# A change to a kernel

A Trainium2 kernel in Tile for eight cores. Each change is traced through the code before it is run; then its result is given, and at the end why.

## The inputs

From the reference program:

~~~python
kernel_name = 'mk_prb_d1_jaxref_r8_953e90'
~~~

The reference program's inputs, by name, type and shape, before any split over the cores:

~~~text
L0_attn_x: bfloat16 [8, 512, 128]
L0_attn_Wq: bfloat16 [128, 128]
L0_attn_bq: bfloat16 [128]
L0_attn_Wk: bfloat16 [128, 128]
L0_attn_bk: bfloat16 [128]
L0_attn_Wv: bfloat16 [128, 128]
L0_attn_bv: bfloat16 [128]
L0_attn_Wpos: bfloat16 [128, 128]
L0_attn_Wf: bfloat16 [128, 128]
L0_attn_bf: bfloat16 [128]
L0_attn_u: bfloat16 [16, 8]
L0_attn_v: bfloat16 [16, 8]
L0_attn_gamma: bfloat16 [128]
L0_attn_beta: bfloat16 [128]
L0_ffn_W13: bfloat16 [8, 128, 688]
L0_ffn_W2: bfloat16 [8, 344, 128]
L0_ffn_Wr: bfloat16 [128, 8]
~~~

## The kernel

This version passes the check below.

~~~python
import math
import ml_dtypes
import numpy as np
from concourse import mybir
BF = mybir.dt.bfloat16
F32 = mybir.dt.float32
A = mybir.AluOpType
AF = mybir.ActivationFunctionType
AX = mybir.AxisListType
S, D, H, HD, E, F = 512, 128, 16, 8, 8, 344
EPS = 1e-5
SCALE = 1.0 / math.sqrt(128.0)
N1 = 2
def input_shard_spec():
    return {"L0_attn_x": (("core_a", "core_b", "hbm"), None, None)}
def _tables():
    w = 1.0 / 10000.0 ** (np.arange(0.0, D, 2.0) / D)
    w2 = np.concatenate([w, w])[:, None]
    m = np.arange(S)[None, :]
    c_tab = np.cos((S - 1 - m) * w2)
    s_tab = np.sin((S - 1 - m) * w2)
    def pe(pos):
        return np.concatenate([np.sin(pos * w[:, None]), np.cos(pos * w[:, None])], 0)
    sel = np.zeros((128, 4, 144))
    for s in range(4):
        for b in range(4):
            h = 4 * b + s
            for c in range(8):
                sel[32 * b + c, s, 8 * h + c] = 1
            sel[32 * b + 8, s, 128 + h] = 1
    keep = np.ones((128, 64))
    keep[127, 48:] = 0
    p = np.arange(128)[:, None]
    c = np.arange(128)[None, :]
    mask_u = (p >= c).astype(np.float32)
    slot = np.concatenate([((p // 8) % 4 == s) for s in range(4)] + [(p // 8 == h) for h in range(16)], 1)
    iota = np.tile(np.arange(8.0), (128, 4))
    parts = dict(
        ident=np.eye(128), slot=slot, iota=iota,
        c0=c_tab[:, :256], s0=s_tab[:, :256], c1=c_tab[:, 256:], s1=s_tab[:, 256:],
        pl=pe(m), pu=pe(m - S), mu=mask_u, keep=keep, sel=sel.reshape(128, -1),
    )
    off, at = {}, 0
    for k, v in parts.items():
        off[k] = (at, at + v.shape[1])
        at += v.shape[1]
    return np.concatenate(list(parts.values()), 1).astype(ml_dtypes.bfloat16), off
def kernel(tc, ins, outs):
    nc = tc.nc
    out = outs[0]
    g = {k.replace("L0_", "").replace("attn_", "").replace("ffn_", ""): v for k, v in ins.items()}
    consts, off = _tables()
    cd = nc.inline_tensor(consts, name="k_consts")
    early = off["c0"][0]
    with tc.sbuf_pool(name="sb", bufs=1) as sb, tc.sbuf_pool(name="wk", bufs=3) as wk, tc.sbuf_pool(
        name="ep", bufs=8
    ) as ep, tc.psum_pool(name="ps", bufs=1) as ps:
        def bank(tag, dt=F32, n=512):
            return ps.tile([128, n], dt, tag=tag, bufs=6 if tag == "sc" else 1, name=tag)
        dmy = sb.tile([128, 2], F32, name="dmy")
        nc.vector.memset(dmy[:], 1.0)
        nc.scalar.activation(out=dmy[:, 1:2], in_=dmy[:, 0:1], func=AF.Sqrt)
        rows = sb.tile([8, 128], BF, name="rows")
        nc.vector.memset(rows[:], 0.0)
        rows2 = sb.tile([2, 128], BF, name="rows2")
        ones = sb.tile([128, 512], BF, name="ones")
        nc.vector.memset(ones[:], 1.0)
        x = sb.tile([128, 4, 128], BF, name="x")
        nc.sync.dma_start(out=x[:], in_=g["x"][0, :, :].rearrange("(p t) d -> p t d", t=4))
        ct = sb.tile([128, consts.shape[1]], BF, name="ct")
        nc.scalar.dma_start(out=ct[:, 0:early], in_=cd[:, 0:early])
        wr = sb.tile([128, 8], BF, name="wr")
        wqkv = sb.tile([128, 3, 128], BF, name="wqkv")
        w13 = sb.tile([128, E, 2 * F], BF, name="w13")
        wpos = sb.tile([128, 128], BF, name="wpos")
        wpv = g["Wpos"].rearrange("(w two) c -> two w c", two=2)
        w2 = sb.tile([128, E, 3, 128], BF, name="w2")
        wf = sb.tile([128, 128], BF, name="wf")
        def row(t, i, n, eng):
            src = g[n]
            src = src[:, :].flatten() if len(src.shape) == 2 else src[:]
            eng.dma_start(out=t[i : i + 1, :], in_=src.rearrange("(a b) -> a b", a=1))
        nc.scalar.dma_start(out=wqkv[:, 0, :], in_=g["Wq"][:, :])
        for i, n in enumerate(("bq", "u", "v", "gamma", "beta")):
            row(rows, i, n, nc.sync)
        nc.scalar.dma_start(out=wr[:], in_=g["Wr"][:, :])
        nc.sync.dma_start(out=wpos[0:64, :], in_=wpv[0, :, :])
        nc.sync.dma_start(out=wpos[64:128, :], in_=wpv[1, :, :])
        nc.sync.dma_start(out=ct[:, early : off["pl"][0]], in_=cd[:, early : off["pl"][0]])
        nc.sync.dma_start(out=w13[:, 0:1, :], in_=g["W13"][0:1, :, :].rearrange("e p f -> p e f"))
        nc.sync.dma_start(out=wqkv[:, 1, :], in_=g["Wk"][:, :])
        nc.sync.dma_start(out=wqkv[:, 2, :], in_=g["Wv"][:, :])
        nc.sync.dma_start(out=w13[:, 1:N1, :], in_=g["W13"][1:N1, :, :].rearrange("e p f -> p e f"))
        for e0, e1 in ((0, N1), (N1, E)):
            for k in range(3):
                n = 128 if k < 2 else 88
                nc.sync.dma_start(
                    out=w2[0:n, e0:e1, k, :],
                    in_=g["W2"][e0:e1, 128 * k : 128 * k + n, :].rearrange("e p d -> p e d"),
                )
            if e0 == 0:
                nc.sync.dma_start(out=ct[:, off["pl"][0] :], in_=cd[:, off["pl"][0] :])
                for i, n in enumerate(("bv", "bf")):
                    row(rows2, i, n, nc.sync)
                nc.sync.dma_start(out=wf[:], in_=g["Wf"][:, :])
        nc.sync.dma_start(out=w13[:, N1:E, :], in_=g["W13"][N1:E, :, :].rearrange("e p f -> p e f"))
        def c_(k):
            return ct[:, off[k][0] : off[k][1]]
        ident = c_("ident")
        slot0 = off["slot"][0]
        pl, pu = c_("pl"), c_("pu")
        muu = c_("mu").bitcast(mybir.dt.uint16)
        va_ = sb.tile([128, 4, 16, 32], BF, name="vaug")
        nc.gpsimd.memset(va_[:], 0.0)
        nc.gpsimd.memset(va_[:, :, :, 8:9], 1.0)
        rp = sb.tile([128, 16, 513], BF, name="rp")
        nc.gpsimd.memset(rp[:, :, 512:513], 0.0)
        zT = sb.tile([128, 513], BF, name="zT")
        nc.gpsimd.memset(zT[:, 512:513], 0.0)
        st = sb.tile([128, 4, 6], F32, name="st")
        mv = sb.tile([128, 4, 2], F32, name="mv")
        for t in range(4):
            nc.vector.bn_stats(st[:, t, :], x[:, t, :])
        for t in range(4):
            nc.vector.bn_aggr(mv[:, t, :], st[:, t, :])
        va = sb.tile([128, 2, 4], F32, name="va")
        nc.vector.tensor_scalar(out=va[:, 0, :], in0=mv[:, :, 1], scalar1=EPS, scalar2=None, op0=A.add)
        nc.vector.tensor_scalar(
            out=va[:, 1, :], in0=mv[:, :, 1], scalar1=1.0 + EPS, scalar2=EPS * EPS, op0=A.mult, op1=A.add
        )
        rstd = sb.tile([128, 2, 4], F32, name="rstd")
        nc.scalar.activation(out=va[:], in_=va[:], func=AF.Sqrt)
        nc.scalar.activation(out=dmy[:, 1:2], in_=va[:, 0, 0:1], func=AF.Silu)
        nc.vector.reciprocal(rstd[:], va[:])
        xn = sb.tile([128, 4, 128], BF, name="xn")
        z = sb.tile([128, 4, 128], BF, name="z")
        for dst, i in ((z, 1), (xn, 0)):
            for t in range(4):
                nc.vector.tensor_scalar(
                    out=dst[:, t, :], in0=x[:, t, :], scalar1=mv[:, t, 0:1], scalar2=rstd[:, i, t : t + 1],
                    op0=A.subtract, op1=A.mult,
                )
        xT = sb.tile([128, 512], BF, name="xT")
        xnT = sb.tile([128, 512], BF, name="xnT")
        def transposed(src, tag):
            p = ps.tile([128, 512], BF, tag=tag, bufs=6 if tag == "sc" else 1, name="tp")
            for t in range(4):
                nc.tensor.transpose(p[:, 128 * t : 128 * t + 128], src[:, t, :], ident)
            return p
        lg = bank("ud")
        def p_logits():
            for t in range(4):
                nc.tensor.matmul(
                    lg[:, 8 * t : 8 * t + 8], lhsT=xT[:, 128 * t : 128 * t + 128], rhs=wr[:], start=True, stop=True
                )
            nc.tensor.matmul(lg[:, 32:40], lhsT=ones[:, 0:128], rhs=wr[:], start=True, stop=True)
        col = sb.tile([128, 8], F32, name="col")
        col2 = sb.tile([128, 2], F32, name="col2")
        betac = sb.tile([128, 1], BF, name="betac")
        wg = sb.tile([128, 3, 128], BF, name="wg")
        bias = sb.tile([128, 2], F32, name="bias")
        tmpb = sb.tile([128, 1], F32, name="tmpb")
        bvt = sb.tile([128, 1], BF, name="bvt")
        dg = sb.tile([128, 3, 128], BF, name="dg")
        wpt = sb.tile([128, 256], BF, name="wpt")
        wps = sb.tile([128, 16, 256], BF, name="wps")
        zb = sb.tile([128, 1], F32, name="zb")
        zb16 = sb.tile([128, 1], BF, name="zb16")
        kb16 = sb.tile([128, 1], BF, name="kb16")
        kb = sb.tile([128, 1], F32, name="kb")
        qu = sb.tile([128, 512], BF, name="qu")
        qv = sb.tile([128, 512], BF, name="qv")
        kmat = sb.tile([128, 512], BF, name="kmat")
        km = sb.tile([128, 4, 512], BF, name="km")
        qss = sb.tile([128, 512], F32, name="qss")
        sdg = sb.tile([128, 64], F32, name="sdg")
        vss = sb.tile([128, 512], BF, name="vss")
        z4 = zT[:, 0:512].rearrange("k (p t) -> k t p", t=4)
        z41 = zT[:, 1:513].rearrange("k (p t) -> k t p", t=4)
        def p_z():
            nc.scalar.activation(
                out=z4, in_=transposed(z, "sc")[:].rearrange("k (t p) -> k t p", t=4), func=AF.Identity, accum_out=zb[:]
            )
            nc.vector.tensor_scalar(out=zb16[:], in0=zb[:], scalar1=-1.0 / S, scalar2=None, op0=A.mult)
        def p_cols():
            cp = ps.tile([128, 8], BF, tag="sc", bufs=6, name="cp")
            nc.tensor.transpose(cp[:], rows[:], ident[0:8, 0:8])
            nc.vector.tensor_copy(out=col[:], in_=cp[:])
            nc.vector.tensor_copy(out=betac[:], in_=col[:, 4:5])
            nc.vector.tensor_scalar(out=wg[:, 0, :], in0=wqkv[:, 0, :], scalar1=col[:, 3:4], scalar2=None, op0=A.mult)
            bp = bank("sc")
            nc.tensor.matmul(bp[:, 0:1], lhsT=wqkv[:, 0, :], rhs=betac[:], start=True, stop=True)
            nc.vector.tensor_tensor(out=tmpb[:], in0=bp[:, 0:1], in1=col[:, 0:1], op=A.add)
            nc.vector.tensor_scalar(out=bias[:, 0:2], in0=col[:, 1:3], scalar1=tmpb[:], scalar2=None, op0=A.add)
        def p_cols2():
            cp = ps.tile([128, 2], BF, tag="sc", bufs=6, name="cp2")
            nc.tensor.transpose(cp[:], rows2[:], ident[0:2, 0:2])
            nc.vector.tensor_copy(out=col2[:], in_=cp[:])
            bp = bank("sc")
            nc.tensor.matmul(bp[:, 1:2], lhsT=wqkv[:, 2, :], rhs=betac[:], start=True, stop=True)
            nc.vector.tensor_tensor(out=bvt[:], in0=bp[:, 1:2], in1=col2[:, 0:1], op=A.add)
            nc.vector.tensor_scalar(out=dg[:, 1, :], in0=ident, scalar1=col2[:, 1:2], scalar2=None, op0=A.mult)
        def p_wpos():
            wp = ps.tile([128, 128], BF, tag="sc", bufs=6, name="wp")
            nc.tensor.transpose(wp[:], wpos[:], ident)
            nc.vector.tensor_copy(out=wpt[:, 0:128], in_=wp[:])
            nc.vector.tensor_scalar(out=wpt[:, 128:192], in0=wp[:, 64:128], scalar1=-1.0, scalar2=None, op0=A.mult)
            nc.vector.tensor_copy(out=wpt[:, 192:256], in_=wp[:, 0:64])
        def p_wps(h):
            nc.gpsimd.tensor_scalar(
                out=wps[:, h, :], in0=wpt[:], scalar1=ct[:, slot0 + 4 + h : slot0 + 5 + h], scalar2=0.0,
                op0=A.mult, op1=A.add,
            )
        def p_q():
            pr = bank("sc")
            nc.tensor.matmul(pr[:], lhsT=wg[:, 0, :], rhs=zT[:, 0:512], start=True, stop=True)
            nc.scalar.activation(out=qv[:], in_=pr[:], func=AF.Identity, bias=bias[:, 1:2])
            nc.scalar.activation(out=qu[:], in_=pr[:], func=AF.Identity, bias=bias[:, 0:1])
        def p_kb():
            nc.vector.tensor_scalar(out=wg[:, 1:3, :], in0=wqkv[:, 1:3, :], scalar1=col[:, 3:4], scalar2=None, op0=A.mult)
            kp = bank("ud")
            nc.tensor.matmul(kp[:, 0:1], lhsT=wg[:, 1, :], rhs=zb16[:], start=True, stop=True)
            nc.vector.tensor_copy(out=kb16[:], in_=kp[:, 0:1])
            nc.vector.tensor_copy(out=kb[:], in_=kb16[:])
        def p_k():
            pr = bank("sc")
            nc.tensor.matmul(pr[:], lhsT=wg[:, 1, :], rhs=zT[:, 0:512], start=True, stop=True)
            nc.scalar.activation(out=kmat[:], in_=pr[:], func=AF.Identity, bias=kb[:])
        def p_km(s):
            nc.gpsimd.tensor_scalar(
                out=km[:, s, :], in0=kmat[:], scalar1=ct[:, slot0 + s : slot0 + s + 1], scalar2=0.0,
                op0=A.mult, op1=A.add,
            )
        def p_v():
            vp = bank("sc")
            for t in range(4):
                nc.tensor.matmul(
                    vp[:, 128 * t : 128 * t + 128], lhsT=zT[:, 128 * t : 128 * t + 128], rhs=wg[:, 2, :],
                    start=True, stop=True,
                )
            nc.scalar.copy(va_[:, :, :, 0:8], vp[:].rearrange("p (t h d) -> p t h d", t=4, d=8))
        def p_sq():
            nc.vector.tensor_scalar(out=dg[:, 0, :], in0=ident, scalar1=bias[:, 0:1], scalar2=None, op0=A.mult)
            nc.vector.tensor_scalar(out=dg[:, 2, :], in0=ident, scalar1=kb[:], scalar2=None, op0=A.mult)
            qs = bank("rv")
            for t in range(4):
                o = qs[:, 128 * t : 128 * t + 128]
                nc.tensor.matmul(o, lhsT=z4[:, t, :], rhs=wg[:, 0, :], start=True, stop=False)
                nc.tensor.matmul(o, lhsT=ones[:, 0:128], rhs=dg[:, 0, :], start=False, stop=True)
            nc.vector.tensor_copy(out=qss[:], in_=qs[:])
        def p_sk():
            ks = bank("rv")
            for t in range(4):
                nc.tensor.matmul(
                    ks[:, 128 * t : 128 * t + 128], lhsT=z41[:, t, :], rhs=wg[:, 1, :], start=True, stop=False
                )
                nc.tensor.matmul(
                    ks[:, 128 * t : 128 * t + 128], lhsT=ones[:, 0:128], rhs=dg[:, 2, :], start=False, stop=True
                )
            nc.vector.tensor_tensor(out=qss[:], in0=ks[:], in1=qss[:], op=A.mult)
            nc.vector.tensor_reduce(
                out=sdg[:], in_=qss[:].rearrange("p (h d) -> p h d", d=8), axis=AX.X, op=A.add
            )
        def p_sv():
            vs = bank("sc")
            for t in range(4):
                nc.tensor.matmul(
                    vs[:, 128 * t : 128 * t + 128], lhsT=z41[:, t, :], rhs=wg[:, 2, :], start=True, stop=True
                )
            nc.vector.tensor_copy(out=vss[:], in_=vs[:])
        def rotate(h, eng):
            tt = wk.tile([128, 2, 2, 256], BF, name="tt")
            for i in range(2):
                r = bank("sc")
                for k in range(2):
                    nc.tensor.matmul(
                        r[:, 256 * k : 256 * k + 256],
                        lhsT=wps[:, h, 128 * k : 128 * k + 128],
                        rhs=qv[:, 256 * i : 256 * i + 256],
                        start=True,
                        stop=True,
                    )
                nc.vector.tensor_tensor(
                    out=tt[:, i].rearrange("p k c -> p (k c)"),
                    in0=r[:],
                    in1=ct[:, off["c0"][0] + 512 * i : off["c0"][0] + 512 * i + 512],
                    op=A.mult,
                )
            eng.tensor_tensor(
                out=rp[:, h, 0:512].rearrange("p (i c) -> p i c", i=2), in0=tt[:, :, 0, :], in1=tt[:, :, 1, :], op=A.add
            )
        xcs = {}
        def scaled(e, tag):
            cb = ps.tile([128, 2, 512], BF, tag=tag, bufs=6 if tag == "sc" else 1, name="cb")
            for k in range(2):
                for t in range(4):
                    nc.tensor.transpose(
                        cb[:, k, 128 * t : 128 * t + 128], cw[:, t, e + k : e + k + 1].to_broadcast([128, 128]), ident
                    )
            xc = sb.tile([128, 2, 512], BF, name=f"xc{e}")
            nc.vector.tensor_tensor(
                out=xc[:], in0=cb[:],
                in1=xnT[:].rearrange("p (a c) -> p a c", a=1).to_broadcast([128, 2, 512]), op=A.mult,
            )
            xcs[e], xcs[e + 1] = xc[:, 0, :], xc[:, 1, :]
        def hidden1(e, f, t0, nt):
            n = 128 if f < 2 else 88
            c0, c1 = 128 * t0, 128 * (t0 + nt)
            h1 = bank("sc")
            nc.tensor.matmul(
                h1[0:n, 0 : c1 - c0], lhsT=w13[:, e, 128 * f : 128 * f + n], rhs=xnT[:, c0:c1], start=True, stop=True
            )
            sl = wk.tile([128, 512], BF, name="sl", bufs=4)
            nc.scalar.activation(out=sl[0:n, 0 : c1 - c0], in_=h1[0:n, 0 : c1 - c0], func=AF.Silu)
            return sl
        def hidden3(e, f, t0, nt, sl, copy=False):
            n = 128 if f < 2 else 88
            c0, c1 = 128 * t0, 128 * (t0 + nt)
            cn = c1 - c0
            h3 = bank("sc")
            nc.tensor.matmul(
                h3[0:n, 0:cn], lhsT=w13[:, e, F + 128 * f : F + 128 * f + n], rhs=xcs[e][:, c0:c1],
                start=True, stop=True,
            )
            hh = wk.tile([128, 512], BF, name="hh", bufs=4)
            if copy:
                h3s = wk.tile([128, 512], BF, name="h3s")
                nc.scalar.copy(h3s[0:n, 0:cn], h3[0:n, 0:cn])
                h3 = h3s
            nc.vector.tensor_tensor(out=hh[0:n, 0:cn], in0=h3[0:n, 0:cn], in1=sl[0:n, 0:cn], op=A.mult)
            return hh
        def ffn(e0, e1, y, between, depth=2, halves=0):
            todo = [(e, f, 0, 4) for e in range(e0, e1 - halves) for f in range(3)]
            for t0 in (0, 2) if halves else ():
                todo += [(e, f, t0, 2) for e in range(e1 - halves, e1) for f in range(3)]
            put = []
            for i, (e, f, t0, nt) in enumerate(todo):
                put += [(i, t) for t in range(t0, t0 + nt)]
            def where(t):
                return (y[t // 2], t % 2) if halves else (y, t)
            ends = {}
            for i, t in put:
                k = t // 2 if halves else 0
                ends.setdefault(k, [(i, t), None])[1] = (i, t)
            hs = {}
            for i in range(len(todo) + depth):
                if i < len(todo):
                    hs[i] = hidden3(*todo[i], hidden1(*todo[i]))
                j = i - depth
                if j >= 0:
                    e, f, t0, nt = todo[j]
                    n = 128 if f < 2 else 88
                    hh = hs.pop(j)
                    for t in range(t0, t0 + nt):
                        yb_, k = where(t)
                        first, last = ends[t // 2 if halves else 0]
                        nc.tensor.matmul(
                            yb_[:, 128 * k : 128 * k + 128],
                            lhsT=hh[0:n, 128 * (t - t0) : 128 * (t - t0) + 128],
                            rhs=w2[0:n, e, f, :],
                            start=(j, t) == first,
                            stop=(j, t) == last,
                            skip_group_check=True,
                        )
                for fn in between.get(i, ()):
                    fn()
        cw = sb.tile([128, 4, 8], BF, name="cw")
        def p_route():
            swr = sb.tile([128, 8], F32, name="swr")
            nc.vector.tensor_copy(out=swr[:], in_=lg[:, 32:40])
            ms = sb.tile([128, 4, 8], F32, name="ms")
            nc.vector.tensor_tensor(
                out=ms[:],
                in0=mv[:, :, 0:1].to_broadcast([128, 4, 8]),
                in1=swr[:].rearrange("p (a e) -> p a e", a=1).to_broadcast([128, 4, 8]),
                op=A.mult,
            )
            lc = sb.tile([128, 4, 8], F32, name="lc")
            nc.vector.tensor_tensor(
                out=lc[:], in0=lg[:, 0:32].rearrange("p (t e) -> p t e", t=4), in1=ms[:], op=A.subtract
            )
            mx = sb.tile([128, 4, 8], F32, name="mx")
            mi = sb.tile([128, 4, 8], mybir.dt.uint32, name="mi")
            for t in range(4):
                nc.vector.max(mx[:, t, :], lc[:, t, :])
            for t in range(4):
                nc.vector.max_index(mi[:, t, :], mx[:, t, :], lc[:, t, :])
            dl = sb.tile([128, 4], F32, name="dl")
            nc.vector.tensor_tensor(out=dl[:], in0=mx[:, :, 0], in1=mx[:, :, 1], op=A.subtract)
            nc.vector.tensor_tensor(out=dl[:], in0=dl[:], in1=rstd[:, 0, :], op=A.mult)
            th = sb.tile([128, 4], F32, name="th")
            nc.scalar.activation(out=th[:], in_=dl[:], func=AF.Tanh, scale=0.5)
            mif = sb.tile([128, 4, 2], F32, name="mif")
            nc.vector.tensor_copy(out=mif[:], in_=mi[:, :, 0:2])
            cwp = sb.tile([128, 2, 4, 8], F32, name="cwp")
            for k in range(2):
                nc.vector.tensor_tensor(
                    out=cwp[:, k],
                    in0=c_("iota").rearrange("p (t e) -> p t e", t=4),
                    in1=mif[:, :, k : k + 1].to_broadcast([128, 4, 8]),
                    op=A.is_equal,
                )
            w12 = sb.tile([128, 4, 2], F32, name="w12")
            nc.vector.tensor_scalar(out=w12[:, :, 0], in0=th[:], scalar1=0.5, scalar2=0.5, op0=A.mult, op1=A.add)
            nc.vector.tensor_scalar(out=w12[:, :, 1], in0=th[:], scalar1=-0.5, scalar2=0.5, op0=A.mult, op1=A.add)
            for k in range(2):
                nc.vector.tensor_tensor(
                    out=cwp[:, k], in0=cwp[:, k], in1=w12[:, :, k : k + 1].to_broadcast([128, 4, 8]), op=A.mult
                )
            nc.vector.tensor_tensor(out=cw[:], in0=cwp[:, 0], in1=cwp[:, 1], op=A.add)
        def rot_half(h, i, tt, tag):
            r = bank(tag)
            for k in range(2):
                nc.tensor.matmul(
                    r[:, 256 * k : 256 * k + 256],
                    lhsT=wps[:, h, 128 * k : 128 * k + 128],
                    rhs=qv[:, 256 * i : 256 * i + 256],
                    start=True,
                    stop=True,
                )
            nc.vector.tensor_tensor(
                out=tt[:, i].rearrange("p k c -> p (k c)"),
                in0=r[:],
                in1=ct[:, off["c0"][0] + 512 * i : off["c0"][0] + 512 * i + 512],
                op=A.mult,
            )
        avs, es = [], {}
        def values(s):
            av = bank("rv")
            for J in range(4):
                for B in range(4):
                    nc.tensor.matmul(
                        av[32 * B : 32 * B + 32, :],
                        lhsT=va_[:, J, 4 * B + s, :],
                        rhs=es[4 * s + J][:, B, :],
                        start=J == 0,
                        stop=J == 3,
                        tile_position=(0, 32 * B),
                        skip_group_check=True,
                    )
            a = sb.tile([128, 512], BF, name=f"avs{s}")
            nc.vector.tensor_copy(out=a[:], in_=av[:])
            avs.append(a)
        def quad(n, fills):
            s, J = divmod(n, 4)
            scs = []
            ud = bank("ud")
            ee = ep.tile([128, 4, 512], BF, name="ee")
            es[n] = ee
            c0 = max(0, 128 * J - 1)
            c1 = 128 * J + 127
            lo = 1 if J == 0 else 0
            ks = slice(128 * J, 128 * J + 128)
            tt = wk.tile([128, 2, 2, 256], BF, name="tt") if s < 3 else None
            hr = 4 * J + s + 1
            place = {} if s == 3 else {-1: 0, 3: 1}
            if s in (1, 2) and J == 1:
                place = {0: 0, 3: 1}
            if -1 in place:
                rot_half(hr, 0, tt, "sc" if n == 0 else "rv")
            for B in range(4):
                nc.tensor.matmul(
                    ud[:, 128 * B + lo : 128 * B + 128], lhsT=pu[:, ks],
                    rhs=rp[:, 4 * B + s, 128 * J + lo : 128 * J + 128],
                    start=True, stop=True, skip_group_check=True,
                )
            for B in range(4):
                h = 4 * B + s
                sc = bank("sc")
                scs.append(sc)
                if J:
                    nc.tensor.matmul(
                        sc[:, 0:c0], lhsT=pu[:, ks], rhs=rp[:, h, 1 : 128 * J],
                        start=True, stop=False, skip_group_check=True,
                    )
                nc.tensor.matmul(
                    sc[:, c0:512], lhsT=pl[:, ks], rhs=rp[:, h, c0:512],
                    start=J == 0, stop=False, skip_group_check=True,
                )
                nc.vector.copy_predicated(sc[:, c0:c1], muu[:, lo:128], ud[:, 128 * B + lo : 128 * B + 128])
                if B in fills:
                    fills[B]()
                if B in place:
                    rot_half(hr, place[B], tt, "sc" if place[B] else "rv")
            if s < 3:
                (nc.vector if J == 3 else nc.gpsimd).tensor_tensor(
                    out=rp[:, hr, 0:512].rearrange("p (i c) -> p i c", i=2),
                    in0=tt[:, :, 0, :], in1=tt[:, :, 1, :], op=A.add,
                )
            if s and J == 0:
                values(s - 1)
            for B in range(4):
                nc.tensor.matmul(
                    scs[B][:],
                    lhsT=km[32 * B : 32 * B + 32, s, ks],
                    rhs=qu[32 * B : 32 * B + 32, :],
                    start=False,
                    stop=True,
                    tile_position=(32 * B, 0),
                    skip_group_check=True,
                )
            for B in range(4):
                nc.scalar.activation(out=ee[:, B, :], in_=scs[B][:], func=AF.Exp, scale=SCALE)
            nc.gpsimd.affine_select(
                out=ee[:, :, c0:c1], in_=ee[:, :, c0:c1], pattern=[[0, 4], [-1, 128 - lo]],
                compare_op=A.not_equal, fill=0.0, base=-lo, channel_multiplier=1,
            )
        w = sb.tile([128, 4, 16], BF, name="w")
        wv = sb.tile([128, 4, 144], BF, name="wv")
        def p_w():
            nc.scalar.activation(out=w[:].rearrange("p t h -> p (t h)"), in_=sdg[:], func=AF.Exp, scale=SCALE)
            nc.vector.tensor_tensor(
                out=wv[:, :, 128:144], in0=w[:], in1=c_("keep").rearrange("p (t h) -> p t h", t=4), op=A.mult
            )
            nc.vector.tensor_tensor(
                out=wv[:, :, 0:128].rearrange("p t (h d) -> p t h d", d=8),
                in0=vss[:].rearrange("p (t h d) -> p t h d", t=4, d=8),
                in1=wv[:, :, 128:144].rearrange("p t (h a) -> p t h a", a=1).to_broadcast([128, 4, 16, 8]),
                op=A.mult,
            )
        at = sb.tile([128, 4, 128], BF, name="at")
        aT = sb.tile([128, 512], BF, name="aT")
        yb = sb.tile([128, 512], F32, name="yb")
        mines = [sb.tile([128, 256], BF, name=f"mine{i}") for i in range(2)]
        everys = [sb.tile([128, 8, 256], BF, name=f"every{i}") for i in range(2)]
        def p_tk(i):
            tk = bank("rv")
            for k in range(2):
                t = 2 * i + k
                o = tk[:, 144 * k : 144 * k + 144]
                nc.tensor.matmul(o, lhsT=ident, rhs=wv[:, t, :], start=True, stop=False)
                for s in range(4):
                    nc.tensor.matmul(
                        o,
                        lhsT=avs[s][:].rearrange("k (p t) -> k t p", t=4)[:, t, :],
                        rhs=ct[:, off["sel"][0] + 144 * s : off["sel"][0] + 144 * s + 144],
                        start=False,
                        stop=s == 3,
                    )
            tkv = tk[:, 0:288].rearrange("p (t c) -> p t c", t=2)
            rc = sb.tile([128, 2, 16], F32, name=f"rc{i}")
            nc.vector.reciprocal(rc[:], tkv[:, :, 128:144])
            nc.vector.tensor_tensor(
                out=at[:, 2 * i : 2 * i + 2, :].rearrange("p t (h d) -> p t h d", d=8),
                in0=tkv[:, :, 0:128].rearrange("p t (h d) -> p t h d", d=8),
                in1=rc[:].rearrange("p t (h a) -> p t h a", a=1).to_broadcast([128, 2, 16, 8]),
                op=A.mult,
            )
        def p_aT():
            nc.vector.tensor_copy(out=aT[:], in_=transposed(at, "rv")[:])
        def p_out():
            fo = bank("rv")
            for t in range(4):
                o = fo[:, 128 * t : 128 * t + 128]
                nc.tensor.matmul(o, lhsT=aT[:, 128 * t : 128 * t + 128], rhs=wf[:], start=True, stop=True)
            nc.vector.tensor_tensor(out=yb[:], in0=fo[:], in1=ya[:], op=A.add)
        with tc.manual_schedule(engines={mybir.EngineType.PE, mybir.EngineType.Pool}):
            wu = bank("rv")
            for i in range(7):
                nc.tensor.matmul(wu[:], lhsT=ones[:, 0:128], rhs=ones[:], start=True, stop=True)
            nc.scalar.copy(xT[:], transposed(x, "sc")[:])
            p_z()
            nc.vector.tensor_copy(out=xnT[:], in_=transposed(xn, "sc")[:])
            p_cols()
            p_wpos()
            p_wps(0)
            p_logits()
            p_q()
            p_kb()
            p_route()
            rotate(0, nc.vector)
            for h in (4, 8, 12):
                p_wps(h)
            first = [(e, f) for e in range(N1) for f in range(3)]
            sls, hhs = {}, {}
            def g1(i):
                sls[i] = hidden1(*first[i], 0, 4)
            def g3(i):
                hhs[i] = hidden3(*first[i], 0, 4, sls.pop(i), copy=True)
            def gy(i):
                e, f = first[i]
                n = 128 if f < 2 else 88
                hh = hhs.pop(i)
                for t in range(4):
                    nc.tensor.matmul(
                        yp[:, 128 * t : 128 * t + 128], lhsT=hh[0:n, 128 * t : 128 * t + 128], rhs=w2[0:n, e, f, :],
                        start=i == 0 and t == 0, stop=False, skip_group_check=True,
                    )
            g1(0)
            p_k()
            g1(1)
            rotate(4, nc.gpsimd)
            g1(2)
            p_km(0)
            p_wps(1)
            p_wps(5)
            scaled(0, "rv")
            yp = bank("rv")
            g3(0)
            rotate(8, nc.gpsimd)
            g3(1)
            g3(2)
            gy(0)
            g1(3)
            g3(3)
            rotate(12, nc.vector)
            gy(1)
            g1(4)
            g3(4)
            gy(2)
            p_v()
            g1(5)
            nc.scalar.activation(out=dmy[0:88, 1:2], in_=sls[5][0:88, 0:1], func=AF.Exp)
            g3(5)
            gy(3)
            p_cols2()
            ya = sb.tile([128, 512], F32, name="ya")
            def p_ya():
                for t in range(4):
                    o = yp[:, 128 * t : 128 * t + 128]
                    for lhsT, rhs in (
                        (ident, x[:, t, :]),
                        (ones[:, 0:128], dg[:, 1, :]),
                        (bvt[:].to_broadcast([128, 128]), wf[:]),
                    ):
                        nc.tensor.matmul(
                            o, lhsT=lhsT, rhs=rhs, start=False, stop=False, skip_group_check=True
                        )
                nc.scalar.copy(ya[:], yp[:])
            fills = {
                0: {0: lambda: gy(4), 1: lambda: gy(5), 2: p_ya},
                12: {},
                13: {1: p_sq},
                14: {1: p_sk},
                15: {1: lambda: scaled(N1, "rv")},
            }
            for n in range(16):
                if n < 10:
                    p_wps(4 * ((n + 2) % 4) + (n + 2) // 4 + 1)
                if n in (1, 5, 9):
                    p_km(n // 4 + 1)
                quad(n, fills.get(n, {}))
            ys = [bank("ud"), bank("sc")]
            ffn(
                N1, E, ys,
                {
                    0: [p_sv],
                    1: [lambda: scaled(N1 + 2, "rv"), p_w, lambda: values(3)],
                    4: [lambda: p_tk(0)],
                    6: [lambda: p_tk(1)],
                    7: [lambda: scaled(N1 + 4, "rv")],
                    8: [p_aT],
                    10: [p_out],
                },
                halves=2,
            )
        with tc.collective(
            replica_groups=[list(range(8))], shared_outs=[e[:] for e in everys], sems=2
        ) as cc:
            for i in range(2):
                nc.vector.tensor_tensor(
                    out=mines[i][:], in0=ys[i][:, 0:256], in1=yb[:, 256 * i : 256 * i + 256], op=A.add
                )
                cc.remote_dma_broadcast_einops(
                    everys[i][:], mines[i][:], remote_sem=cc.sems[i], repeat="R p f -> S p R f"
                )
            for i in range(2):
                cc.wait_inc(cc.sems[i], 16, acquire=[everys[i][:]])
                for k in range(2):
                    (nc.sync if k else nc.scalar).dma_start(
                        out=out[4 * k : 4 * k + 4, :, :].rearrange("r (p t) d -> p r t d", t=4)[:, :, 2 * i : 2 * i + 2, :],
                        in_=everys[i][:, 4 * k : 4 * k + 4, :].rearrange("p r (t d) -> p r t d", t=2),
                    )
~~~

## The check

Each version is built for the chip and then run in the instruction-level simulator with its race detector on. The run must end, and the outputs must be finite and agree with the reference within bounds. A version can fail by a data race, a semaphore race, a deadlock, NaN or inf, wrong values, a read of memory that it has not written, or a refusal by the build. The simulator fills memory that was never written with NaN and refuses most reads of bytes that still belong to an earlier tile. Tile gives a tile its slot at its first write; tiles of one tag take their slots in the order in which the code first writes them, while other ready work may be reordered; a deadlock over slots is found when the kernel is built.

## Change 1, to the kernel above

~~~diff
--- before.py
+++ after.py
@@ -1,7 +1,7 @@
 import math
 import ml_dtypes
 import numpy as np
-from concourse import mybir
+from concourse import bass, mybir
 BF = mybir.dt.bfloat16
 F32 = mybir.dt.float32
 A = mybir.AluOpType
@@ -10,6 +10,7 @@
 S, D, H, HD, E, F = 512, 128, 16, 8, 8, 344
 EPS = 1e-5
 SCALE = 1.0 / math.sqrt(128.0)
+LO, HI = 1e-26, 1e26
 N1 = 2
 def input_shard_spec():
     return {"L0_attn_x": (("core_a", "core_b", "hbm"), None, None)}
@@ -329,7 +330,7 @@
                 h3 = h3s
             nc.vector.tensor_tensor(out=hh[0:n, 0:cn], in0=h3[0:n, 0:cn], in1=sl[0:n, 0:cn], op=A.mult)
             return hh
-        def ffn(e0, e1, y, between, depth=2, halves=0):
+        def ffn(e0, e1, y, between, depth=2, halves=0, start=0, upto=None, hs=None):
             todo = [(e, f, 0, 4) for e in range(e0, e1 - halves) for f in range(3)]
             for t0 in (0, 2) if halves else ():
                 todo += [(e, f, t0, 2) for e in range(e1 - halves, e1) for f in range(3)]
@@ -342,8 +343,8 @@
             for i, t in put:
                 k = t // 2 if halves else 0
                 ends.setdefault(k, [(i, t), None])[1] = (i, t)
-            hs = {}
-            for i in range(len(todo) + depth):
+            hs = {} if hs is None else hs
+            for i in range(start, len(todo) + depth if upto is None else upto):
                 if i < len(todo):
                     hs[i] = hidden3(*todo[i], hidden1(*todo[i]))
                 j = i - depth
@@ -364,6 +365,7 @@
                         )
                 for fn in between.get(i, ()):
                     fn()
+            return hs
         cw = sb.tile([128, 4, 8], BF, name="cw")
         def p_route():
             swr = sb.tile([128, 8], F32, name="swr")
@@ -520,6 +522,9 @@
             )
         at = sb.tile([128, 4, 128], BF, name="at")
         aT = sb.tile([128, 512], BF, name="aT")
+        ok = sb.tile([128, 4, 16], BF, name="ok")
+        cnt = sb.tile([1, 1], F32, name="cnt")
+        flag = sb.tile([1, 1], mybir.dt.int32, name="flag")
         yb = sb.tile([128, 512], F32, name="yb")
         mines = [sb.tile([128, 256], BF, name=f"mine{i}") for i in range(2)]
         everys = [sb.tile([128, 8, 256], BF, name=f"every{i}") for i in range(2)]
@@ -538,6 +543,12 @@
                         stop=s == 3,
                     )
             tkv = tk[:, 0:288].rearrange("p (t c) -> p t c", t=2)
+            sums = tkv[:, :, 128:144]
+            low = sb.tile([128, 2, 16], F32, name=f"low{i}")
+            nc.vector.tensor_scalar(out=low[:], in0=sums, scalar1=LO, scalar2=None, op0=A.is_ge)
+            nc.vector.scalar_tensor_tensor(
+                out=ok[:, 2 * i : 2 * i + 2, :], in0=sums, scalar=HI, in1=low[:], op0=A.is_le, op1=A.mult
+            )
             rc = sb.tile([128, 2, 16], F32, name=f"rc{i}")
             nc.vector.reciprocal(rc[:], tkv[:, :, 128:144])
             nc.vector.tensor_tensor(
@@ -546,6 +557,13 @@
                 in1=rc[:].rearrange("p t (h a) -> p t h a", a=1).to_broadcast([128, 2, 16, 8]),
                 op=A.mult,
             )
+        def p_flag():
+            fp = bank("rv")
+            nc.tensor.matmul(
+                fp[0:1, 0:64], lhsT=ones[:, 0:1], rhs=ok[:].rearrange("p t h -> p (t h)"), start=True, stop=True
+            )
+            nc.vector.tensor_reduce(out=cnt[:], in_=fp[0:1, 0:64], axis=AX.X, op=A.min)
+            nc.vector.tensor_scalar(out=flag[:], in0=cnt[:], scalar1=127.5, scalar2=None, op0=A.is_lt)
         def p_aT():
             nc.vector.tensor_copy(out=aT[:], in_=transposed(at, "rv")[:])
         def p_out():
@@ -554,6 +572,67 @@
                 o = fo[:, 128 * t : 128 * t + 128]
                 nc.tensor.matmul(o, lhsT=aT[:, 128 * t : 128 * t + 128], rhs=wf[:], start=True, stop=True)
             nc.vector.tensor_tensor(out=yb[:], in0=fo[:], in1=ya[:], op=A.add)
+        def exact():
+            with tc.For_i(0, 16, 1) as h:
+                qm = wk.tile([128, 512], BF, name="qm", bufs=1)
+                nc.vector.tensor_scalar(
+                    out=qm[:], in0=qu[:], scalar1=ct[:, bass.ds(h + (slot0 + 4), 1)], scalar2=None, op0=A.mult
+                )
+                rh = wk.tile([128, 513], BF, name="rh", bufs=1)
+                nc.vector.tensor_copy(out=rh[:], in_=rp[:, bass.ds(h, 1), :].rearrange("p a c -> p (a c)"))
+                vh = wk.tile([128, 4, 8], BF, name="vh", bufs=1)
+                nc.vector.tensor_copy(
+                    out=vh[:], in_=va_[:, :, bass.ds(h, 1), 0:8].rearrange("p t a d -> p t (a d)")
+                )
+                oh = wk.tile([128, 4, 8], BF, name="oh", bufs=1)
+                q4 = qm[:].rearrange("k (p t) -> k t p", t=4)
+                l4 = rh[:, 0:512].rearrange("k (p t) -> k t p", t=4)
+                u4 = rh[:, 1:513].rearrange("k (p t) -> k t p", t=4)
+                for t in range(4):
+                    best = None
+                    for lhsT, rhs, op, base, sign in (
+                        (l4, pl, A.is_ge, t, 1),
+                        (u4, pu, A.is_ge, t + 2, -1),
+                        (None, None, A.is_equal, t + 1, 1),
+                    ):
+                        sp = bank("rv")
+                        nc.tensor.matmul(sp[:], lhsT=q4[:, t, :], rhs=kmat[:], start=True, stop=lhsT is None)
+                        if lhsT is not None:
+                            nc.tensor.matmul(sp[:], lhsT=lhsT[:, t, :], rhs=rhs, start=False, stop=True)
+                        sx = wk.tile([128, 512], F32, name="sx", bufs=1)
+                        nc.vector.tensor_copy(out=sx[:], in_=sp[:])
+                        sm = wk.tile([128, 512], F32, name="sm", bufs=2)
+                        nc.gpsimd.affine_select(
+                            out=sm[:], in_=sx[:], pattern=[[-sign, 512]], compare_op=op, fill=-3.0e38,
+                            base=sign * base, channel_multiplier=4 * sign,
+                        )
+                        if best is not None:
+                            nc.vector.tensor_tensor(out=sm[:], in0=sm[:], in1=best[:], op=A.max)
+                        best = sm
+                    top = wk.tile([128, 1], F32, name="top", bufs=1)
+                    nc.vector.tensor_reduce(out=top[:], in_=best[:], axis=AX.X, op=A.max)
+                    nc.vector.tensor_scalar(
+                        out=best[:], in0=best[:], scalar1=top[:], scalar2=None, op0=A.subtract
+                    )
+                    eb = wk.tile([128, 512], BF, name="eb", bufs=1)
+                    den = wk.tile([128, 1], F32, name="den", bufs=1)
+                    nc.scalar.activation(out=eb[:], in_=best[:], func=AF.Exp, scale=SCALE, accum_out=den[:])
+                    nc.vector.reciprocal(den[:], den[:])
+                    ebv = eb[:].rearrange("p (t c) -> p t c", t=4)
+                    ebT = wk.tile([128, 512], BF, name="ebT", bufs=1)
+                    nc.vector.tensor_copy(out=ebT[:], in_=transposed(ebv, "rv")[:])
+                    vo = bank("rv")
+                    for J in range(4):
+                        nc.tensor.matmul(
+                            vo[:, 0:8], lhsT=ebT[:, 128 * J : 128 * J + 128], rhs=vh[:, J, :],
+                            start=J == 0, stop=J == 3,
+                        )
+                    nc.vector.tensor_scalar(
+                        out=oh[:, t, :], in0=vo[:, 0:8], scalar1=den[:], scalar2=None, op0=A.mult
+                    )
+                nc.vector.tensor_copy(out=at[:, :, bass.ds(h * 8, 8)], in_=oh[:])
+            p_aT()
+            p_out()
         with tc.manual_schedule(engines={mybir.EngineType.PE, mybir.EngineType.Pool}):
             wu = bank("rv")
             for i in range(7):
@@ -641,19 +720,25 @@
                     p_km(n // 4 + 1)
                 quad(n, fills.get(n, {}))
             ys = [bank("ud"), bank("sc")]
-            ffn(
+            carry = ffn(
                 N1, E, ys,
                 {
                     0: [p_sv],
                     1: [lambda: scaled(N1 + 2, "rv"), p_w, lambda: values(3)],
                     4: [lambda: p_tk(0)],
                     6: [lambda: p_tk(1)],
-                    7: [lambda: scaled(N1 + 4, "rv")],
+                    7: [p_flag, lambda: scaled(N1 + 4, "rv")],
                     8: [p_aT],
                     10: [p_out],
                 },
                 halves=2,
-            )
+                upto=3 * (E - N1 - 2) + 1,
+            )
+        bad = nc.values_load(flag[0:1, 0:1], min_val=0, max_val=1)
+        with tc.If(bad == 1, preferred_fallthrough_block=False):
+            exact()
+        with tc.manual_schedule(engines={mybir.EngineType.PE}):
+            ffn(N1, E, ys, {}, halves=2, start=3 * (E - N1 - 2) + 1, hs=carry)
         with tc.collective(
             replica_groups=[list(range(8))], shared_outs=[e[:] for e in everys], sems=2
         ) as cc:
~~~

### Trace

1. The diff, hunk by hunk.
 - Imports `bass`; adds `LO, HI`.
 - `ffn` gains `start`, `upto`, `hs` and returns `hs`; touches tags `sc`, `sl`, `hh` and the two `ys` banks.
 - New `sb` tiles: `ok` [128,4,16] bf16, `cnt` [1,1] fp32, `flag` [1,1] int32.
 - `p_tk` adds `low{i}` and writes half of `ok` from the `rv` bank.
 - `p_flag`: one matmul into `rv`, a min, a compare into `flag`.
 - `exact()`: a 16-trip `For_i` using `rv`, ten new `wk` tags, then `at`, `aT`, `yb`.
 - Tail: `ffn` is cut at `upto=13`; `values_load`, `tc.If`, then a second `ffn` from 13.

2. Does the cut lose or repeat work? `E - N1 = 6`, `halves=2`, so `todo` has 4·3 = 12 full items, then 6 for `t0=0` and 6 for `t0=2`: 24. `upto = 3*(6-2)+1 = 13`. The first call runs i = 0..12. At i = 0 it makes item 0 and no y matmul; at i = 2 it consumes item 0; at i = 12 it makes item 12 and consumes item 10. `carry` holds items 11 and 12. The second call runs i = 13..25: i = 13 makes item 13 and pops 11; i = 23 makes 23 and pops 21; i = 25 pops 23. Every item is made and popped once.

3. Are start and stop flags still right? `ends` is rebuilt from the same `todo`, so `first` stays (0,0) for `ys[0]` and (0,2) for `ys[1]`, both in call one. The lasts are (17,1) and (23,3), both in call two. No `start=True` recurs on these banks.

4. Are callbacks dropped? The old keys are 0, 1, 4, 6, 7, 8, 10, all below 13, and call two passes `{}`. `scaled(N1 + 4, "rv")` at 7 fills `xcs[6]` and `xcs[7]`, which item 12 (e = 6) reads first. The dictionary persists, so call two finds it.

5. Can the carried `hh` tiles block slots? `hh` has 4 slots. Items 11 and 12 are live over the branch; item 13 takes a third, then `hs.pop` frees 11. `exact()` allocates no `hh`, `sl` or `sc`. Three live at most, as within the uncut loop.

6. PSUM: the banks are `rv` 1, `ud` 1, `sc` 6, eight in all, before and after. `exact()` calls `bank("rv")` and `transposed(ebv, "rv")`, and through `p_aT` and `p_out` `transposed(at, "rv")` and `bank("rv")`, only. The Trainium skill's PSUM page says a `first_mm` matmul clears bits over its own 2 KiB bank; the open groups are in `ud` and one `sc` bank, so neither loses its bits if the branch runs.

7. Is the one-slot `rv` order solvable? In call one: `scaled(4)` and `values(3)` at 1, `p_tk(0)` at 4, `p_tk(1)` at 6, `fp` then `scaled(6)` at 7, `at` transpose at 8, `fo` at 10. `fp` is read only by the reduce into `cnt`; nothing later needs it, so `scaled(6)` gets the slot. In `p_tk` all reads of `tk` (the two compares, reciprocal, multiply) precede the next `rv` tile. No tile is held across a later one of the tag.

8. Operands of the flag path. `low` reads PSUM `sums` into fp32 SBUF. `scalar_tensor_tensor` takes `in0=sums` from PSUM and `in1=low[:]` from SBUF: one PSUM tensor, within the PSUM page's limit for VectorE. The output is bf16 in SBUF with no accumulation. `ok[:, 0:2]` comes from `p_tk(0)`, `ok[:, 2:4]` from `p_tk(1)`; all 64 columns are written before `p_flag`. The matmul is [128,1] by [128,64], both bf16, giving fp32 at `fp[0:1, 0:64]`. The reduce reads exactly those columns. A count of 128 is exact, 128 < 127.5 is false, and `flag` becomes 0; 127 would make it 1. `min_val=0, max_val=1` covers both.

9. Which way will the branch go? The sums are those by which the passing code divides. Row 511 (p = 127, t = 3) has `keep` 0, but its other key scores remain in the sum. For drawn inputs of ordinary scale, scores times `SCALE` give sums far inside 1e-26..1e26. The drawn values are not printed, so this is likely rather than proved. A skip leaves `yb` from `p_out`, as before.

10. If taken, is the path computable? Head h: `slot0 + 4 + h` is the column for p // 8 == h, so `qm` keeps the head's eight rows and its product with the full `kmat` is that head's score. `l4` over `rh[:, 0:512]` is row r = 4p+t; the keep condition 4p + t - c >= 0 is c <= r. `u4` over columns 1..512 is row r+1, with -4p - t - 2 + c >= 0, so c >= r+2. The third clause keeps c = r+1 with no position term. The three cover all 512 columns once, matching the main path's zero at c = r+1.

11. Slots there: `sm` has two. For t = 0, sm1, sm2, max, sm3 reuses sm1 after the max reads it; then `best` is sm3. At t = 1 sm4 takes sm2's slot, free after the second max, and sm5 waits for sm3's `Exp`, earlier in the code. `sx`, `eb`, `ebT` have one slot each and their readers precede the next write. `oh` is fully written for t = 0..3 before its copy into `at`.

12. Operand rules there: GpSimd `affine_select` reads `sx` and writes `sm`, both SBUF, which is why `sx` is copied out first. `top` and `den` are fp32 [128,1]; `accum_out` is fp32. The dynamic slices `bass.ds(h + (slot0 + 4), 1)`, `ds(h, 1)`, `ds(h * 8, 8)` stay on the free axis and end in range at h = 15: head 15, columns 120..127. Masked entries are -3.0e38, finite, and the max over the three clauses replaces every one with that column's kept score.

13. SBUF growth: `qm` 1024, `rh` 1026, `sx` 2048, `sm` 4096, `eb` 1024, `ebT` 1024 and small tiles, about 10.5 KiB. The large existing items (`ee` 32 KiB, `rp` 16 KiB, `w13` 11 KiB and the rest) come to roughly 155 KiB, so about 165 of the 208 KiB usable.

14. Ordering round the branch: `flag` is written by VectorE and read by `values_load`; Tile tracks the tile and generates the wait. Writes of `at`, `aT`, `yb` in the branch follow the earlier readers by the same tracking, and the final add of `yb` comes after the `If` in code. The loop's back edge is a full barrier with semaphore reset; no data has been sent to another core yet, since the sends read `mines`, which are computed from `yb`, and the branch writes `yb`. The second block fixes PE order only; its `ffn` issues no Pool work.

15. Weighing: no certain fault emerged. The riskiest new access is the open accumulation in `ys` carried over the `If`, closed by `sp = bank("rv")` and the unchanged `first`/`last` pairs. What remains is the builder's treatment of a register loop inside a branch and dynamic scalar slices, which the printed lines do not decide. The forecast is that the version passes.

Verdict before the run: it passes the check (chance of passing: 75 in 100).

### Result

The version passed the check.

## Why change 1 passed

A near version deadlocked:

~~~text
concourse.bass_interp.DeadlockException: Deadlock detected!
Tile sc_1472 (needed by I-1452, BassTileConditionalBlock from kernel.py::738) is waiting for a slot of tag 'sc' (without tag= or offset=, a tile's tag is its name) of pool 'ps' (bufs=6); only 1 of that tag's slots is held (by sc_1188), but this control-flow block can't start until as many are free as its body uses.
If the tiles on a line above must be live at the same time, raise bufs= for their tag or give some of them another tag.
Core 0, ins I-1680, InstMatmult from kernel.py::311 deadlocked waiting for instruction I-1636, InstMatmult from kernel.py::599 to start in instruction I-1680
[cut]
~~~

From that version to this one:

~~~diff
--- before.py
+++ after.py
@@ -596,5 +596,5 @@
                         (None, None, A.is_equal, t + 1, 1),
                     ):
-                        sp = bank("sc")
+                        sp = bank("rv")
                         nc.tensor.matmul(sp[:], lhsT=q4[:, t, :], rhs=kmat[:], start=True, stop=lhsT is None)
                         if lhsT is not None:
~~~

The riskiest place is the pair `ys = [bank("ud"), bank("sc")]`, held open across `tc.If`. The first `ffn` call stops after i = 12 with both accumulations unfinished, and the closing matmuls come only in the second call, after the `If`. So one of the six `sc` slots stays occupied while the branch waits to start.

The near version wrote `sp = bank("sc")` inside `exact()`. Its message gives the deciding rule: a control-flow block "can't start until as many are free as its body uses", and one slot is held "by sc_1188". That tile is likely `ys[1]`, whose release needs the matmuls behind the block. With 12 `sp` tiles per head on a tag of six, the body likely asked for all six while five could be free. That count is inferred, not printed. Tile finds this while building, so no program results.

Here `sp = bank("rv")` removes `sc` from the body. Every PSUM tile of `exact()` (`sp`, the transposes, `vo`, `fo`) uses `rv`, one slot, each read out before the next is written. Nothing holds `rv` at the branch: the last earlier tile, `fo` of `p_out` at key 10, is released by the add into `yb`. `ud` is held but unused inside.

On a chip. No chip run of this version is shown, and a pass in the simulator leaves that open.

The trace in hindsight. The forecast was right. Steps 5 to 7 decided it: "`exact()` allocates no `hh`, `sl` or `sc`", an open group sits in one `sc` bank, and no `rv` tile is held across a later one. Step 15 credits `sp = bank("rv")` with guarding the open accumulation; what the near run shows it prevents is the slot wait of the block, a rule the trace never states.

Step 10 is false in "matching the main path's zero at c = r+1": only `ee` is zeroed there, and `p_w` supplies the weight exp(`SCALE`·q·k) through `wv`.

The result settles step 15's doubt whether the builder accepts the register loop and dynamic slices. Whether the branch was taken, as step 9 asks, no printed line shows.

To carry over. When a loop is split around a conditional block, list the tiles still open at the split and check that, for each pool tag, the slots left free cover what the block's body uses.
